# A change to a kernel

A Trainium2 kernel in raw Bass. Each change is traced through the code before it is run; then its result is given, and at the end why.

## The inputs

The reference program's inputs, by name, type and shape:

~~~text
x: float32 [16, 64, 256]
ctx_1024: float32 [16, 256, 256]
L0_xattn_Wq: float32 [256, 256]
L0_xattn_Wk: float32 [256, 256]
L0_xattn_Wv: float32 [256, 256]
L0_xattn_Wo: float32 [256, 256]
L0_xattn_pre_g: float32 [256]
L0_xattn_pre_b: float32 [256]
L0_xattn_ln_g: float32 [256]
L0_xattn_ln_b: float32 [256]
L0_attn_W_qkv: float32 [256, 768]
L0_attn_b_qkv: float32 [768]
L0_attn_W_out: float32 [256, 256]
L0_attn_b_out: float32 [256]
L0_ffn_Wg: float32 [256, 8]
L0_ffn_W1: float32 [8, 256, 1024]
L0_ffn_b1: float32 [8, 1024]
L0_ffn_W2: float32 [8, 1024, 256]
L0_ffn_b2: float32 [8, 256]
~~~

## The kernel

This version passes the check below. Parts that the changes do not touch are left out, as marked.

~~~python
import numpy as np
import concourse.bass as bass
from concourse import mybir
from contextlib import ExitStack
FP32 = mybir.dt.float32
ALU = mybir.AluOpType
ACT = mybir.ActivationFunctionType
AX = mybir.AxisListType
P = 128
B, SQ, D = 16, 64, 256
SK = 256
PAIRS = B // 2
DK = D // P
XH, XD = 8, 32
EPS = 1e-5
CLIP = 10000.0
XSCALE = 1.0 / 16.0
E, FF, CAP = 8, 1024, 256
NT = PAIRS
AH, AD = 16, 16
# ... lines 21 to 26 stand in the diff
SHIFTS = [26, 22, 18, 14, 10, 6, 2, 0]
ROUTE = {name: k + 1 for k, name in enumerate(
    ("lead", "gt_bf", "eq_bf", "eqok", "sel_bf", "slot"))}
SW_ALL = 16 * 6
ACONST = 22
FCONST = 1
def build(nc, t, h_dram, out):
    ctx = ExitStack()
    with ctx:
        def sb(name, shape, dt=FP32):
            return ctx.enter_context(nc.sbuf_tensor(name, shape, dt))
        def sem(name):
            return ctx.enter_context(nc.semaphore(name))
        def at_least(engine, s, value, start=0):
            if not isinstance(value, int) or value > 0:
                engine.wait_ge(s, value + start)
# ... lines 43 to 56 stand in the diff
        shared = sb("shared", [P, 8, 1024])
        ctxT = [shared[:, u, :].rearrange("p (c n) -> p c n", c=DK) for u in range(2)]
        ctxN = [shared[:, 2 + u, :].rearrange("p (k n) -> p k n", k=4) for u in range(2)]
        zN = [shared[:, 4 + u, :].rearrange("p (k n) -> p k n", k=4) for u in range(2)]
        c_stats = sb("c_stats", [P, 4, 6])
        c_mv = sb("c_mv", [P, 4, 2])
        c_negmean = sb("c_negmean", [P, 4])
        c_veps = sb("c_veps", [P, 4])
        c_rstd = sb("c_rstd", [P, 4])
        zT = shared[:, 6, :].rearrange("p (c n) -> p c n", c=DK)
# ... lines 67 to 78 stand in the diff
        o_negmean, o_veps, o_rstd = sb("o_negmean", [P, 1]), sb("o_veps", [P, 1]), sb("o_rstd", [P, 1])
        zo, ong, on = sb("zo", [P, D]), sb("ong", [P, D]), sb("on", [P, D])
        onT = sb("onT", [P, DK, P])
        sw = sb("sw", [P, 3, DK, D])
        swo = sb("swo", [P, DK, D])
        bqk = sb("bqk", [P, 2, 2])
        bv, bo = sb("bv", [P, D]), sb("bo", [P, D])
# ... lines 86 to 101 stand in the diff
        f_stats, f_mv = sb("f_stats", [P, 6]), sb("f_mv", [P, 2])
        f_negmean, f_veps, f_rstd = sb("f_negmean", [P, 1]), sb("f_veps", [P, 1]), sb("f_rstd", [P, 1])
        hh = [sb(f"hh{u}", [P, D]) for u in range(2)]
        hT = sb("hT", [P, DK, P])
        wg = sb("wg", [P, DK, E])
        wg_rep = sb("wg_rep", [P, DK, E, 16])
        gate = sb("gate", [P, NT, E])
# ... lines 109 to 113 left out
        base = [sb(f"base{u}", [P, 1], I32) for u in range(2)]
# ... lines 115 to 119 left out
        lead_rows = sb("lead_rows", [P, E])
        lead = sb("lead", [P, E])
        eqok = sb("eqok", [P, NT, E])
        gt_bf, eq_bf, sel_bf = (sb(n, [P, NT, E], BF16) for n in ("gt_bf", "eq_bf", "sel_bf"))
        slot = sb("slot", [P, NT, E])
        slot_ids = sb("slot_ids", [P, CAP], BF16)
        info = sb("info", [P, E, NT, 5], BF16)
        g_rest, g_rest2 = sb("g_rest", [P, NT, E]), sb("g_rest2", [P, NT, E])
        hot = sb("hot", [P, NT, CAP], BF16)
        found = sb("found", [P, 2, 5])
        token = [sb(f"token{u}", [P, 2]) for u in range(2)]
        g_part = sb("g_part", [P, 2])
        g_slot = [sb(f"g_slot{u}", [P, 2]) for u in range(2)]
# ... lines 133 to 144 stand in the diff
        R = [bank[2], bank[3]]
        PT = [bank[4], bank[5]]
        O = bank[6][:, 0:XH * (XD + 1)].rearrange("p (h e) -> p h e", h=XH)
        wv_in, w_in, x0_in, x_in = sem("wv_in"), sem("w_in"), sem("x0_in"), sem("x_in")
        ctxT_in = [sem(f"ctxT_in{u}") for u in range(2)]
        ctxN_in = [sem(f"ctxN_in{u}") for u in range(2)]
        const_set = sem("const_set")
        bdq_zero = sem("bdq_zero")
        x_mv_set, x_rr_set = sem("x_mv_set"), sem("x_rr_set")
        max_step, stat_step, o_step, x_step, p_step = (sem(n) for n in ("max_step", "stat_step", "o_step", "x_step", "p_step"))
        cstat_set, z_set, zq_set = sem("cstat_set"), sem("z_set"), sem("zq_set")
        v_mm, zT_mm, zqT_mm, k_mm, q_mm = sem("v_mm"), sem("zT_mm"), sem("zqT_mm"), sem("k_mm"), sem("q_mm")
        v_set, zTa_set, zTv_set, zqT_set, k_set, q_set = sem("v_set"), sem("zTa_set"), sem("zTv_set"), sem("zqT_set"), sem("k_set"), sem("q_set")
        s_mm, nmx_set, nlo_set, exp_set, elo_set, guard_set = (sem(n) for n in ("s_mm", "nmx_set", "nlo_set", "exp_set", "elo_set", "guard_set"))
        pT_mm, pT_setv, pT_seta, pv_mm, o_set, ostat_set = (sem(n) for n in ("pT_mm", "pT_setv", "pT_seta", "pv_mm", "o_set", "ostat_set"))
        ro_set, zo_set, on_set, xb_set = sem("ro_set"), sem("zo_set"), sem("on_set"), sem("xb_set")
        onT_mm, onT_set, wo_mm, wo_set = sem("onT_mm"), sem("onT_set"), sem("wo_mm"), sem("wo_set")
        out_done = sem("out_done")
        on_step, mh_set, x_chain = sem("on_step"), sem("mh_set"), sem("x_chain")
        sw_in = sem("sw_in")
        aconst_set = sem("aconst_set")
        gelu_set = sem("gelu_set")
        a_step, ar_set, z1_set, x2b_set = sem("a_step"), sem("ar_set"), sem("z1_set"), sem("x2b_set")
        z1T_mm, z1T_set, qk_mm, sqT_set, bdk_set, av_mm, av_set = (sem(n) for n in (
            "z1T_mm", "z1T_set", "qk_mm", "sqT_set", "bdk_set", "av_mm", "av_set"))
        as_mm, amax_step, aexp_set, apT_mm, apT_set, apv_mm, ao_step = (sem(n) for n in (
            "as_mm", "amax_step", "aexp_set", "apT_mm", "apT_set", "apv_mm", "ao_step"))
        aoT_mm, aoT_set, ap_mm, x3_step, fr_set, h_set, hT_mm, hT_set, lg_mm, lg_set = (sem(n) for n in (
            "aoT_mm", "aoT_set", "ap_mm", "x3_step", "fr_set", "h_set", "hT_mm", "hT_set", "lg_mm", "lg_set"))
        x3_out = [sem(f"x3_out{u}") for u in range(2)]
        h_out = [sem(f"h_out{u}") for u in range(2)]
# ... lines 176 to 181 stand in the diff
        hot_set, found_mm, found_step, exT_mm, exT_set = (sem(n) for n in (
            "hot_set", "found_mm", "found_step", "exT_mm", "exT_set"))
# ... lines 184 to 190 stand in the diff
        passed, half_set = sem("passed"), sem("half_set")
        block = ctx.enter_context(nc.Block())
        def schedule(step, loop, after={}):
            for n in range(2):
                step(n, n % 2, n + 1, True, n > 0, True, False)
                after.get(n, lambda: None)()
            with loop(1, 3) as i:
                step(2 * i, 0, i + 1, True, True, True, True)
                step(2 * i + 1, 1, i + 2, True, True, True, True)
            after.get(NT - 3, lambda: None)()
            for n in range(NT - 2, NT):
                step(n, n % 2, (n + 1) // 2 + 1, n < NT - 1, True, False, True)
                after.get(n, lambda: None)()
        @block.sync
        def _(sp):
            for s in (*x3_out, *h_out):
                sp.sem_inc(s, 16)
            def load_pair(m, u):
# ... lines 209 to 211 left out
                else:
                    src_T = t["ctxT"][:, bass.ds(m * 512, 512)]
                    src_N = t["ctx"][bass.ds(m * 512, 512), :]
                at_least(sp, z_set, m - 1)
                alone(sp)
                sp.dma_start(ctxN[u][:, :, :], src_N.rearrange("(k p) d -> p k d", p=P)).then_inc(ctxN_in[u], 16)
                at_least(sp, v_mm, 2 * (m - 1))
                alone(sp)
                sp.dma_start(ctxT[u][:, :, :], src_T.rearrange("(c p) n -> p c n", p=P)).then_inc(ctxT_in[u], 16)
            x_pairs = t["x"].rearrange("(b p) d -> p b d", p=P)
            sp.dma_start(x[:, 0:1, :], x_pairs[:, 0:1, :]).then_inc(x0_in, 16)
            sp.dma_start(wv[:, :, :], t["wv"].rearrange("(c p) n -> p c n", p=P)).then_inc(wv_in, 16)
            load_pair(0, 0)
            sp.dma_start(x[:, 1:PAIRS, :], x_pairs[:, 1:PAIRS, :]).then_inc(x_in, 16)
            for w, n in ((wk, "wk"), (wq, "wq"), (wo, "wo")):
                sp.dma_start(w[:, :, :], t[n].rearrange("(c p) n -> p c n", p=P)).then_inc(w_in, 16)
            for w, n in ((preg, "preg"), (preb, "preb")):
                sp.dma_start(w[:, :], t[n]).then_inc(w_in, 16)
            for w, n in ((lng, "lng"), (lnb, "lnb")):
                sp.dma_start(w[:, :], t[n].rearrange("(a n) -> a n", a=1).to_broadcast([P, D])).then_inc(w_in, 16)
            load_pair(1, 1)
            with sp.Fori(0, 3) as i:
                load_pair(2 * i + 2, 0)
                load_pair(2 * i + 3, 1)
            sp.dma_start(sw[:, :, :, :], t["sw"].rearrange("w (c p) n -> p w c n", p=P)).then_inc(sw_in, 16)
            sp.dma_start(swo[:, :, :], t["swo"].rearrange("(c p) n -> p c n", p=P)).then_inc(sw_in, 16)
            sp.dma_start(wg[:, :, :], t["wg"].rearrange("(c p) n -> p c n", p=P)).then_inc(sw_in, 16)
            sp.dma_start(bqk[:, :, :], t["bqk"]).then_inc(sw_in, 16)
            for w, n in ((bv, "bv"), (bo, "bo")):
# ... lines 241 to 251 stand in the diff
            with sp.Fori(0, NT // 2) as i:
                for u in range(2):
                    n = 2 * i + u
                    sp.wait_ge(x3_step, 4 * n + 1)
                    alone(sp)
                    sp.dma_start(out[bass.ds(n * P, P), :], x3[u][:, :]).then_inc(x3_out[u], 16)
                    sp.wait_ge(h_set, n + 1)
                    alone(sp)
                    sp.dma_start(h_dram[bass.ds(n * P, P), :], hh[u][:, :]).then_inc(h_out[u], 16)
            with sp.Fori(1, 4) as i:
                load_expert(2 * i, 0)
                load_expert(2 * i + 1, 1)
            for q in range(2):
                sp.wait_ge(y_out[q], 16 * E)
        W_ALL = 16 * 7
        @block.tensor
        def _(pe):
            pe.sem_inc(onT_mm, 1)
            mm, tr = nc.tensor.matmul, nc.tensor.transpose
            def keys_values(m, u, half):
                for k in range(2):
                    kt = 2 * half + k
                    for c in range(DK):
                        last = mm(R[half][:, k * D:(k + 1) * D], ctxT[u][:, c, kt * P:(kt + 1) * P], wv[:, c, :],
# ... lines 276 to 288 left out
            def key_project(m, g):
# ... lines 290 to 292 left out
                for c in range(DK):
                    last = mm(R[g][:, :], wk[:, c, g * P:(g + 1) * P], zT[:, c, :], start=(c == 0), stop=(c == DK - 1))
                last.then_inc(k_mm, 1)
            def query_project(m, post):
                pe.wait_ge(zqT_set, m + 1)
                if post:
                    pe.wait_ge(onT_set, m - 1)
                for g in range(2):
                    for c in range(DK):
                        last = mm(X[:, g * P:(g + 1) * P], wq[:, c, g * P:(g + 1) * P], zqT[:, c, :], start=(c == 0), stop=(c == DK - 1))
# ... lines 303 to 308 left out
            def out_project(n, to):
                pe.wait_ge(onT_set, n + 1)
                for c in range(DK):
                    last = mm(to[:, 0:D], onT[:, c, :], wo[:, c, :], start=(c == 0), stop=(c == DK - 1))
                last.then_inc(wo_mm, 1)
            def scores(n, p):
                at_least(pe, max_step, 12 * n + 3 * p - 5)
                for j in range(2):
                    h = 2 * p + j
                    for b in range(2):
                        last = mm(S[p % 2][64 * b:64 * b + 64, j * SK:(j + 1) * SK],
                                  bdq[:, h // 4, h % 4, 64 * b:64 * b + 64], kT[:, h // 4, b * SK:(b + 1) * SK],
# ... lines 321 to 355 left out
            def xattn_step(n, u, load, proj, post, ahead, second):
# ... lines 357 to 361 left out
                if proj:
# ... lines 363 to 365 left out
                    pe.wait_ge(ctxT_in[w], 16 * load)
# ... lines 367 to 437 left out
            def ao_transpose(n):
# ... lines 439 to 441 left out
                else:
                    pe.wait_ge(x3_step, 4 * n - 3)
# ... lines 444 to 478 left out
            def attn_step(n, u, load, proj, post, ahead, second):
# ... lines 480 to 488 left out
                if second:
# ... lines 490 to 494 left out
                if post:
                    ao_project(n - 1)
                pe.wait_ge(av_set, n + 1)
                at_least(pe, ao_step, 2 * n)
                if second:
# ... lines 500 to 509 left out
            schedule(xattn_step, pe.Fori)
            schedule(attn_step, pe.Fori, {0: xattn_last, 1: lambda: pe.wait_ge(wg_set, 1)})
            attn_last()
            pe.wait_ge(fconst_set, FCONST)
            for k in range(len(SHIFTS)):
                pe.wait_ge(search_step, 3 * k + 2)
                mm(X[:, 0:1], group1[:, :], enough[:, :], start=True, stop=True).then_inc(votes_mm, 1)
# ... lines 517 to 522 left out
            mm(X[:, 0:E], ones_f[:, :], lead[:, :], start=True, stop=True).then_inc(lim_mm, 1)
            def marked(to, marks, start, stop):
                mm(to, upto_bf[:, :], marks[:, :, :], start=start, stop=False)
                for k in range(NT - 1):
                    last = mm(to[:, (k + 1) * E:NT * E], ones_bf[:, :],
                              marks[:, k:k + 1, :].to_broadcast([P, NT - 1 - k, E]), start=False,
# ... lines 529 to 531 left out
            for k in range(NT):
                mm(R[0][:, 0:NT * E], ones_bf[:, :], gt_bf[:, k:k + 1, :].to_broadcast([P, NT, E]),
                   start=(k == 0), stop=False)
            pe.wait_ge(route_step, ROUTE["eq_bf"])
            marked(R[0][:, 0:NT * E], eq_bf, False, True).then_inc(tie_mm, 1)
            pe.wait_ge(route_step, ROUTE["sel_bf"])
            marked(R[1][:, 0:NT * E], sel_bf, True, True).then_inc(slot_mm, 1)
            def slots(e):
                pe.wait_ge(hot_set, e + 1)
                at_least(pe, found_step, 4 * e - 3)
                for q in range(2):
                    for k in range(NT):
                        last = mm(X[:, 8 * q:8 * q + 5], hot[:, k, q * P:(q + 1) * P],
                                  info[:, bass.ds(e, 1), k, :], start=(k == 0), stop=(k == NT - 1))
                last.then_inc(found_mm, 1)
            def ex_transpose(e, u, turn):
                for q in range(2):
                    pe.wait_ge(ex_in[u][q], 16 * turn)
                    for c in range(DK):
                        last = tr(bank[6][:, c * CAP + q * P:c * CAP + (q + 1) * P], ex[u][q][:, c * P:(c + 1) * P],
                                  ident[:, :])
                last.then_inc(exT_mm, 1)
# ... lines 554 to 577 stand in the diff
                up(e, u, range(2, 8))
                down(e, u, 0)
                if more:
                    ex_transpose(e + 1, 1 - u, turn + u)
                down(e, u, 1)
# ... lines 583 to 585 left out
            schedule(ffn_step, pe.Fori)
        @block.vector
        def _(dve):
            dve.sem_inc(lg_set, 1)
            v = nc.vector
            def link(ins, s, value, apart=False):
                ins.then_inc(s, 1)
                dve.wait_ge(s, value)
                if apart:
                    alone(dve)
            def ctx_stats(m, u, load):
                dve.wait_ge(ctxN_in[u], 16 * load)
                at_least(dve, z_set, m)
                for k in range(4):
                    last = v.bn_stats(c_stats[:, k, :], ctxN[u][:, k, :])
                link(last, stat_step, 2 * m + 1, True)
                for k in range(4):
                    last = v.bn_aggr(c_mv[:, k, :], c_stats[:, k, :])
                link(last, stat_step, 2 * m + 2)
                v.tensor_scalar(c_negmean[:, :], c_mv[:, :, 0], -1.0, None, ALU.mult)
                v.tensor_scalar(c_veps[:, :], c_mv[:, :, 1], EPS, None, ALU.add).then_inc(cstat_set, 1)
            def query(m):
                at_least(dve, zqT_mm, m)
                v.tensor_scalar(zq[:, :], x[:, bass.ds(m, 1), :], x_negmean[:, bass.ds(m, 1)], x_rr[:, bass.ds(m, 1)],
# ... lines 610 to 613 left out
            def evac_q(m):
                dve.wait_ge(q_mm, m + 1)
                for j in range(4):
                    last = v.tensor_copy(bdq[32 * j:32 * j + 32, :, j, :],
                                         X[32 * j:32 * j + 32, 0:D].rearrange("p (g n) -> p g n", g=2))
                last.then_inc(q_set, 1)
            def row_max(n, p):
                dve.wait_ge(s_mm, 4 * n + p + 1)
                h = slice(2 * p, 2 * p + 2)
                link(v.tensor_scalar(prob[:, h, :], S[p % 2][:, :].rearrange("p (j k) -> p j k", j=2),
                                     CLIP / XSCALE, -CLIP / XSCALE, ALU.min, ALU.max), max_step, 12 * n + 3 * p + 1)
                link(v.reduce_max(mx[:, h], prob[:, h, :], AX.X), max_step, 12 * n + 3 * p + 2)
                v.tensor_scalar(nmx[:, h], mx[:, h], -XSCALE, None, ALU.mult).then_inc(max_step, 1)
            def evac_probT(n, p):
                dve.wait_ge(pT_mm, 4 * n + p + 1)
                v.tensor_copy(probT[:, 2 * p:2 * p + 2, :, :],
# ... lines 630 to 636 left out
            def query_stats(first, last_, base_):
                for b in range(first, last_):
                    last = v.bn_stats(x_stats[:, b, :], x[:, b, :])
                link(last, x_step, base_ + 1)
                for b in range(first, last_):
                    last = v.bn_aggr(x_mv[:, b, :], x_stats[:, b, :])
                link(last, x_step, base_ + 2)
                pairs = slice(first, last_)
                v.tensor_scalar(x_negmean[:, pairs], x_mv[:, pairs, 0], -1.0, None, ALU.mult)
                v.tensor_scalar(x_v[:, pairs], x_mv[:, pairs, 1], EPS, None, ALU.add).then_inc(x_step, 1)
# ... lines 647 to 710 left out
            def attn_max(n, g):
# ... lines 712 to 715 left out
                v.tensor_tensor(aprob[:, hs, :], grid, amx[:, hs, :].to_broadcast([P, 8, SQ]),
                                ALU.subtract).then_inc(amax_step, 1)
# ... lines 718 to 726 left out
            def attn_evac_v(m, u):
                dve.wait_ge(av_mm, m + 1)
                for r in range(2):
                    rows = slice(64 * r, 64 * r + 64)
# ... lines 731 to 736 left out
            def attn_norm(n):
                dve.wait_ge(apv_mm, n + 1)
                link(v.reciprocal(asum[:, :, :], AO[:, :, AD:AD + 1]), ao_step, 2 * n + 1)
                v.tensor_tensor(ao[:, :].rearrange("p (h e) -> p h e", h=AH), AO[:, :, 0:AD],
                                asum[:, :, :].to_broadcast([P, AH, AD]), ALU.mult).then_inc(ao_step, 1)
            def attn_residual(n, u, sent):
# ... lines 743 to 751 left out
                v.tensor_scalar(f_veps[:, :], f_mv[:, 1:2], EPS, None, ALU.add).then_inc(x3_step, 1)
# ... lines 753 to 756 left out
            def keep_logits(n):
                dve.wait_ge(lg_mm, n + 1)
                v.tensor_copy(gate_row[:, bass.ds(n * P, P)], LG).then_inc(lg_set, 1)
            def attn_first():
                v.tensor_copy(wg_rep[:, :, :, :], wg[:, :, :].rearrange("p c (e a) -> p c e a", a=1)
                              .to_broadcast([P, DK, E, 16])).then_inc(wg_set, 1)
# ... lines 763 to 768 left out
            def attn_step(n, u, load, proj, post, ahead, second):
# ... lines 770 to 782 left out
                if post:
                    attn_residual(n - 1, 1 - u, load - 2)
# ... lines 785 to 791 left out
            schedule(xattn_step, dve.Fori)
            z_out(NT - 1)
            schedule(attn_step, dve.Fori, {0: lambda: evac_onT(NT - 1)})
            attn_last()
            dve.wait_ge(gate_set, 3)
            for k, shift in enumerate(SHIFTS):
# ... lines 798 to 800 left out
                link(v.tensor_scalar(over[:, :], gates[:, :], at.bitcast(FP32), None, ALU.is_ge, ALU.add,
                                     accum_out=cnt[:, :]), search_step, 3 * k + 1)
                v.tensor_scalar(enough[:, :], cnt[:, :], CAP - 0.5, None, ALU.is_ge).then_inc(search_step, 1)
# ... lines 804 to 810 left out
                link(ins, search_step, 3 * k + 3)
                if k + 1 < len(SHIFTS):
                    v.tensor_tensor(thr[:, :], older[:, :], delta[:, :], ALU.bitwise_or)
                link(v.tensor_tensor(new[:, :], old[:, :], delta[:, :], ALU.bitwise_or), base_step, k + 1)
                if k == 1:
                    dve.wait_ge(row_mm, 1)
                    for h in range(2):
                        last = v.tensor_copy(
                            gate[:, 4 * h:4 * h + 4, :],
                            S[h][:, :].rearrange("p (t e j) -> p t e j", t=4, e=E)[:, :, :, 0])
                    last.then_inc(gate_col_set, 1)
            least = base[0][:, :].bitcast(FP32)
            def route(ins, name):
                link(ins, route_step, ROUTE[name])
# ... lines 825 to 827 left out
            bound = X[:, 0:E].rearrange("p (a e) -> p a e", a=1).to_broadcast([P, NT, E])
# ... lines 829 to 831 left out
            route(v.scalar_tensor_tensor(eqok[:, :, :], R[0][:, 0:NT * E].rearrange("p (t e) -> p t e", t=NT),
                                         float(CAP), eq_bf[:, :, :], ALU.is_le, ALU.mult), "eqok")
            route(v.tensor_tensor(sel_bf[:, :, :], eqok[:, :, :], gt_bf[:, :, :], ALU.add), "sel_bf")
            dve.wait_ge(slot_mm, 1)
            route(v.tensor_tensor(slot[:, :, :], R[1][:, 0:NT * E].rearrange("p (t e) -> p t e", t=NT),
                                  sel_bf[:, :, :], ALU.mult), "slot")
            def one_hot(e):
                for k in range(NT):
                    last = v.tensor_scalar(hot[:, k, :], slot_ids[:, :], slot[:, k, bass.ds(e, 1)], None, ALU.is_equal)
                last.then_inc(hot_set, 1)
            def find(e, u):
                dve.wait_ge(found_mm, e + 1)
                link(v.tensor_copy(found[:, :, :], X[:, 0:16].rearrange("p (q c) -> p q c", q=2)[:, :, 0:5]),
                     found_step, 4 * e + 1)
                for q in range(2):
                    last = v.tensor_tensor(tok[u][q][:, :], found[:, q, 0:1], found[:, q, 1:2], ALU.add)
                last.then_inc(found_step, 1)
                v.tensor_tensor(token[u][:, :], found[:, :, 0], found[:, :, 1], ALU.add)
                link(v.tensor_tensor(g_part[:, :], found[:, :, 2], found[:, :, 3], ALU.add), found_step, 4 * e + 3)
# ... lines 851 to 857 stand in the diff
                    alone(dve)
                v.tensor_copy(tok_out[u][q][:, :], token[u][:, q:q + 1])
                dve.wait_ge(down_mm, 2 * e + q + 1)
                link(v.tensor_tensor(yb[:, q, :], bank[4 + q][:, 0:D], b2[u][:, :], ALU.add), y_step, 4 * e + 2 * q + 1)
# ... lines 862 to 875 stand in the diff
            one_hot(1)
            evac_exT(0)
            schedule(ffn_step, dve.Fori)
        @block.scalar
        def _(act):
            for s in (wo_set, hT_set):
                act.sem_inc(s, 1)
            a = nc.scalar
            def exps(n, p):
                act.wait_ge(max_step, 12 * n + 3 * p + 3)
                for j in range(2):
                    h = 2 * p + j
                    last = a.activation(prob[:, h, :], prob[:, h, :], ACT.Exp,
                                        bias=nmx[:, h:h + 1], scale=XSCALE)
                last.then_inc(exp_set, 1)
            def evac_v(m, u, half):
                act.wait_ge(v_mm, 2 * m + half + 1)
                at_least(act, pv_mm, m - 1)
                a.copy(v1[u][:, 2 * half:2 * half + 2, :, 0:XD],
                       R[half][:, :].rearrange("p (k h e) -> p k h e", k=2, h=XH)).then_inc(v_set, 1)
            def evac_k(m, g):
                act.wait_ge(k_mm, 2 * m + g + 1)
                a.copy(kT[:, g, :], R[g][:, :]).then_inc(k_set, 1)
            def evac_z(m):
                act.wait_ge(zT_mm, 2 * m + 1)
                a.activation(zT[:, 0, :], R[0][:, :], ACT.Identity, bias=preb[:, 0:1], scale=preg[:, 0:1]).then_inc(zTa_set, 1)
                act.wait_ge(zqT_mm, m + 1)
                for c in range(DK):
                    last = a.activation(zqT[:, c, :], X[:, c * P:(c + 1) * P], ACT.Identity, bias=preb[:, c:c + 1],
                                        scale=preg[:, c:c + 1])
                last.then_inc(zqT_set, 1)
            def evac_probT(n, p):
                act.wait_ge(pT_mm, 4 * n + p + 1)
                a.copy(probT[:, 2 * p:2 * p + 2, :, :],
                       PT[1][:, :].rearrange("p (j k n) -> p j k n", j=2, k=2)).then_inc(pT_seta, 1)
            def evac_wo(n, bank_):
                act.wait_ge(wo_mm, n + 1)
                a.copy(wo_out[:, bass.ds(n, 1), :], bank_[:, 0:D].rearrange("p (a n) -> p a n", a=1)).then_inc(wo_set, 1)
# ... lines 914 to 920 left out
            def xattn_step(n, u, load, proj, post, ahead, second):
# ... lines 922 to 942 left out
                if post:
                    evac_wo(n - 1, R[0] if proj else X)
            def gelus(first, last_):
                act.wait_ge(wo_set, last_ + 1)
                for n in range(first, last_):
                    a.activation(wo_out[:, n, :], wo_out[:, n, :], ACT.Gelu).then_inc(gelu_set, 1)
            def evac_z1T(m):
                act.wait_ge(z1T_mm, m + 1)
                a.copy(z1T[:, :, :], R[0][:, 0:D].rearrange("p (c n) -> p c n", c=DK)).then_inc(z1T_set, 1)
            def evac_sq(m):
                act.wait_ge(qk_mm, m + 1)
                for g in range(2):
                    last = a.activation(sqT[:, g, :], R[1][:, g * P:(g + 1) * P], ACT.Identity, bias=bqk[:, 0, g:g + 1])
                last.then_inc(sqT_set, 1)
            def attn_exp(n, g):
                act.wait_ge(amax_step, 4 * n + 2 * g + 2)
                hs = slice(8 * g, 8 * g + 8)
                a.activation(aprob[:, hs, :], aprob[:, hs, :], ACT.Exp, scale=ASCALE).then_inc(aexp_set, 1)
            def evac_aoT(n):
                act.wait_ge(aoT_mm, n + 1)
                a.copy(aoT[:, :, :], X[:, 0:D].rearrange("p (c n) -> p c n", c=DK)).then_inc(aoT_set, 1)
            def evac_hT(n):
                act.wait_ge(hT_mm, n + 1)
                a.copy(hT[:, :, :], R[1][:, 0:D].rearrange("p (c n) -> p c n", c=DK)).then_inc(hT_set, 1)
            def evac_aprobT(n, g):
                act.wait_ge(apT_mm, 2 * n + g + 1)
                a.copy(aprobT[:, 4 * g:4 * g + 4, :], PT[g][:, :].rearrange("p (k n) -> p k n", k=4)).then_inc(apT_set, 1)
            def attn_step(n, u, load, proj, post, ahead, second):
                if second:
# ... lines 972 to 974 left out
                if post:
# ... lines 976 to 982 left out
            def attn_last():
                act.wait_ge(lg_set, NT - 2 + 1)
                a.activation(gate_row[:, 0:(NT - 2) * P], gate_row[:, 0:(NT - 2) * P], ACT.Sigmoid)
                act.sem_inc(passed, 1)
# ... lines 987 to 990 left out
            schedule(xattn_step, act.Fori, {NT - 3: lambda: gelus(0, 2)})
            gelus(2, NT - 1)
            schedule(attn_step, act.Fori, {0: lambda: evac_wo(NT - 1, X), 1: lambda: gelus(NT - 1, NT)})
# ... lines 994 to 996 left out
            a.activation(gate_row[:, (NT - 2) * P:(NT - 1) * P], gate_row[:, (NT - 2) * P:(NT - 1) * P],
                         ACT.Sigmoid).then_inc(gate_set, 1)
            act.wait_ge(gate_set, 1)
            a.copy(gate_hi[:, 0:(NT - 1) * P], upper[:, 0:(NT - 1) * P])
            act.wait_ge(lg_mm, NT)
# ... lines 1002 to 1014 stand in the diff
            g.memset(minus_half[:, :], -0.5).then_inc(half_set, 1)
            aconst = [0]
            def link(ins, s, value):
                ins.then_inc(s, 1)
                pool.wait_ge(s, value)
            def z_ctx(m, u):
                pool.wait_ge(cstat_set, m + 1)
                link(g.tensor_tensor(c_rstd[:, :], c_veps[:, :], minus_half[:, 0:4], ALU.pow), p_step, m + 1)
                at_least(pool, zT_mm, 2 * m - 2)
                alone(pool)
# ... lines 1025 to 1031 left out
            def norm_out(n):
                pool.wait_ge(zo_set, n + 1)
                at_least(pool, onT_mm, n, 1)
                link(g.tensor_tensor(ong[:, :], zo[:, :], lng[:, :], ALU.mult), on_step, n + 1)
                link(g.tensor_tensor(on[:, :], ong[:, :], lnb[:, :], ALU.add), on_set, n + 1)
                g.tensor_tensor(x_base[:, bass.ds(n, 1), :], x[:, bass.ds(n, 1), :],
                                on[:, :].rearrange("p (a n) -> p a n", a=1), ALU.add).then_inc(xb_set, 1)
            def query_rstd(first, last_, turn):
                pool.wait_ge(x_step, 3 * turn + 3)
                done = 5 * turn
                c = slice(first, last_)
                half = minus_half[:, c]
                link(g.tensor_tensor(x_r[:, c], x_v[:, c], half, ALU.pow), x_chain, done + 1)
                link(g.tensor_tensor(x_rr[:, c], x_r[:, c], x_r[:, c], ALU.mult), x_chain, done + 2)
                link(g.tensor_tensor(x_r2[:, c], x_rr[:, c], x_mv[:, c, 1], ALU.mult), x_chain, done + 3)
                link(g.tensor_scalar(x_rr[:, c], x_r2[:, c], EPS, None, ALU.add), x_chain, done + 4)
                link(g.tensor_tensor(x_r2[:, c], x_rr[:, c], half, ALU.pow), x_chain, done + 5)
                g.tensor_tensor(x_rr[:, c], x_r2[:, c], x_r[:, c], ALU.mult).then_inc(x_rr_set, 1)
            def xattn_first():
# ... lines 1051 to 1057 left out
                g.memset(bdq[:, :, :, :], 0.0).then_inc(const_set, 1)
# ... lines 1059 to 1061 left out
                query_rstd(1, PAIRS, 1)
# ... lines 1063 to 1073 left out
                pick(head_rows[:, :, :], ALU.is_ge, 0, [[-16, 8], [0, SQ]], 1, 0.0)
                pick(head_rows[:, :, :], ALU.is_ge, 15, [[16, 8], [0, SQ]], -1, 0.0)
                fill(causal[:, :, :], 0.0)
                pick(causal[:, :, :], ALU.is_ge, 0, [[0, 8], [-1, SQ]], 1, MASKED)
                fill(rep_id[:, :], 0.0)
                pick(rep_id[:, :].rearrange("p (b q) -> p b q", b=2), ALU.not_equal, 0, [[0, 2], [-1, SQ]], 1, 1.0)
# ... lines 1080 to 1084 left out
                pick(group1[:, :].rearrange("p (e j) -> p e j", e=E), ALU.is_ge, 0, [[-16, E], [0, 16]], 1, 0.0)
                pick(group1[:, :].rearrange("p (e j) -> p e j", e=E), ALU.is_ge, 15, [[16, E], [0, 16]], -1, 0.0)
# ... lines 1087 to 1091 left out
                pick(lead_rows[:, :], ALU.not_equal, 0, [[-16, E]], 1, 1.0)
                g.iota(chan[:, :], [[0, 1]], base=0, channel_multiplier=1)
                g.iota(slot_ids[:, :], [[1, CAP]], base=1, channel_multiplier=0, allow_small_or_imprecise_dtypes=True)
                g.iota(info[:, :, :, 0], [[0, E], [0, NT]], base=0, channel_multiplier=1, allow_small_or_imprecise_dtypes=True)
                g.iota(info[:, :, :, 1], [[0, E], [P, NT]], base=0, channel_multiplier=0,
                       allow_small_or_imprecise_dtypes=True).then_inc(fconst_set, 1)
                assert aconst[0] == ACONST, aconst
            def xattn_step(n, u, load, proj, post, ahead, second):
                if post:
                    rstd_out(n - 1)
                if post:
                    norm_out(n - 1)
                if ahead:
# ... lines 1105 to 1113 left out
            def bias_residual(m):
                g.tensor_tensor(x2b[:, bass.ds(m, 1), :], x2[:, bass.ds(m, 1), :],
                                bo[:, :].rearrange("p (a n) -> p a n", a=1), ALU.add).then_inc(x2b_set, 1)
            def attn_step(n, u, load, proj, post, ahead, second):
                if ahead:
                    link_pow(a_rstd, a_veps, a_step, 4 * n + 12, ar_set)
                    bias_residual(n + 2)
                if post:
                    link_pow(f_rstd, f_veps, x3_step, 4 * n, fr_set)
            def attn_last():
                link_pow(f_rstd, f_veps, x3_step, 4 * NT, fr_set)
            xattn_first()
            schedule(xattn_step, pool.Fori)
            rstd_out(NT - 1)
            norm_out(NT - 1)
            schedule(attn_step, pool.Fori)
            attn_last()
            def part(ins, value):
                link(ins, info_step, value)
# ... lines 1133 to 1135 left out
            part(g.tensor_tensor(g_rest[:, :, :], gate[:, :, :], view[:, :, :, 2], ALU.subtract), 2)
            part(g.tensor_copy(view[:, :, :, 3], g_rest[:, :, :]), 3)
            g.tensor_tensor(view[:, :, :, 4], g_rest[:, :, :], view[:, :, :, 3], ALU.subtract).then_inc(info_set, 1)
            def gather(e, u):
                pool.wait_ge(found_step, 4 * e + 2)
                at_least(pool, exT_mm, e - 1)
                alone(pool)
                for q in range(2):
                    g.indirect_dma_start(ex[u][q][:, :], None, h_dram[:, :],
                                         bass.IndirectOffsetOnAxis(ap=tok[u][q][:, :], axis=0)).then_inc(ex_in[u][q], 16)
            def scatter(e, u):
                for q in range(2):
                    at_least(pool, y_out[q], 16 * e)
                for q in range(2):
                    pool.wait_ge(y_step, 4 * e + 2 * q + 2)
# ... lines 1151 to 1168 stand in the diff
    from concourse import mybir as _mybir
    from concourse.bass_utils import run_bass_kernel_spmd as _run
    a = {k: _np.asarray(v) for k, v in inputs.items()}
    ctx = a["ctx_1024"].reshape(B * SK, D)
    heads = a["L0_attn_W_qkv"].reshape(D, AH, 3, AD)
    head_b = a["L0_attn_b_qkv"].reshape(AH, 3, AD)
    laid = {
        "x": a["x"].reshape(B * SQ, D), "ctx": ctx, "ctxT": ctx.T,
        "wq": a["L0_xattn_Wq"], "wk": a["L0_xattn_Wk"], "wv": a["L0_xattn_Wv"], "wo": a["L0_xattn_Wo"],
# ... lines 1178 to 1182 left out
        "wg": a["L0_ffn_Wg"], "w1": a["L0_ffn_W1"], "w2": a["L0_ffn_W2"],
        "b1": a["L0_ffn_b1"].reshape(E, FC, P).transpose(2, 0, 1), "b2": a["L0_ffn_b2"],
# ... lines 1185 to 1187 left out
    for name, arr in laid.items():
        arr = _np.ascontiguousarray(arr)
        arrays[f"in_{name}"] = arr
        t[name] = nc.dram_tensor(f"in_{name}", arr.shape, _mybir.dt.from_np(arr.dtype), kind="ExternalInput").ap()
    h_dram = nc.dram_tensor("h_dram", (B * SQ, D), FP32, kind="Internal").ap()
    out = nc.dram_tensor("out_0", (B * SQ, D), FP32, kind="ExternalOutput").ap()
    build(nc, t, h_dram, out)
    r = _run(nc, [arrays], core_ids=[0])
    return r.results[0]["out_0"].reshape(B, SQ, D)
~~~

## The check

Each version is built for the chip and then run in the instruction-level simulator with its race detector on. The run must end, and the outputs must be finite and agree with the reference within bounds. A version can fail by a data race, a semaphore race, a deadlock, NaN or inf, wrong values, a read of memory that it has not written, or a refusal by the build. The simulator fills memory that was never written with NaN and refuses most reads of bytes that still belong to an earlier tile.

## Change 1, to the kernel above

~~~diff
--- before.py
+++ after.py
@@ -21,6 +21,7 @@
 ASCALE = 0.25
 MASKED = -1e30
 BF16 = mybir.dt.bfloat16
+F32R = mybir.dt.float32r
 I32 = mybir.dt.int32
 U32 = mybir.dt.uint32
 FC = FF // P
@@ -43,14 +44,21 @@
         def alone(engine):
             engine.sem_inc(passed, 1)
         bank = [ctx.enter_context(nc.psum_tensor(f"bank{i}", [P, 512], FP32)) for i in range(8)]
-        wq, wk, wv, wo = (sb(n, [P, DK, D]) for n in ("wq", "wk", "wv", "wo"))
         preg, preb = sb("preg", [P, DK]), sb("preb", [P, DK])
         lng, lnb = sb("lng", [P, D]), sb("lnb", [P, D])
         ident = sb("ident", [P, P])
         minus_half = sb("minus_half", [P, 8])
-        x = sb("x", [P, PAIRS, D])
-        x_base = sb("x_base", [P, PAIRS, D])
-        wo_out = sb("wo_out", [P, PAIRS, D])
+        with ExitStack() as early:
+            def first(name, shape):
+                return early.enter_context(nc.sbuf_tensor(name, shape, FP32))
+            arena = first("arena", [P, 9, 2048])
+            wq, wk, wv, wo = (first(n, [P, DK, D]) for n in ("wq", "wk", "wv", "wo"))
+            bdq = first("bdq", [P, 2, 4, P])
+        w1_h, w1_l, w2_h, w2_l = ([sb(f"w{k}_{u}", [P, c, 2048 // c], F32R) for u in range(2)]
+                                  for k, c in (("1_h", DK), ("1_l", DK), ("2_h", FC), ("2_l", FC)))
+        hid = sb("hid", [P, FC, CAP])
+        hid_h, hid_l = (sb(n, [P, FC, CAP], F32R) for n in ("hid_h", "hid_l"))
+        x, x_base, wo_out = (arena[:, k, :].rearrange("p (n d) -> p n d", n=PAIRS) for k in range(3))
         x_stats, x_mv = sb("x_stats", [P, PAIRS, 6]), sb("x_mv", [P, PAIRS, 2])
         x_r2 = sb("x_r2", [P, PAIRS])
         x_negmean, x_r, x_v, x_rr = (sb(n, [P, PAIRS]) for n in ("x_negmean", "x_r", "x_v", "x_rr"))
@@ -67,12 +75,11 @@
         zq = sb("zq", [P, D])
         zqT = sb("zqT", [P, DK, P])
         kT = shared[:, 7, :].rearrange("p (c n) -> p c n", c=2)
-        bdq = sb("bdq", [P, 2, 4, P])
         v1 = [sb(f"v1_{u}", [P, 4, XH, XD + 1]) for u in range(2)]
         mx, tmx, nmx = sb("mx", [P, XH]), sb("tmx", [P, XH]), sb("nmx", [P, XH])
         nlo, elo = sb("nlo", [P, XH]), sb("elo", [P, XH])
-        prob = sb("prob", [P, XH, SK])
-        probT = sb("probT", [P, XH, 2, P])
+        prob = arena[:, 5, :].rearrange("p (h k) -> p h k", h=XH)
+        probT = arena[:, 6, :].rearrange("p (h k n) -> p h k n", h=XH, k=2)
         rsum = sb("rsum", [P, XH, 1])
         o_n = sb("o_n", [P, D])
         o_stats, o_mv = sb("o_stats", [P, 6]), sb("o_mv", [P, 2])
@@ -86,16 +93,16 @@
         head_rows = sb("head_rows", [P, 8, SQ])
         causal = sb("causal", [P, 8, SQ], BF16)
         rep_id = sb("rep_id", [P, P], BF16)
-        x2, x2b = sb("x2", [P, NT, D]), sb("x2b", [P, NT, D])
+        x2, x2b = (arena[:, k, :].rearrange("p (n d) -> p n d", n=NT) for k in (3, 4))
         a_stats, a_mv = sb("a_stats", [P, 6]), sb("a_mv", [P, 2])
         a_negmean, a_veps, a_rstd = sb("a_negmean", [P, 1]), sb("a_veps", [P, 1]), sb("a_rstd", [P, 1])
         z1, z1T = sb("z1", [P, D]), sb("z1T", [P, DK, P])
         sqT = sb("sqT", [P, 2, P])
-        bdk = sb("bdk", [P, 2, 2, 8, SQ])
+        bdk = arena[:, 7, :].rearrange("p (g b h k) -> p g b h k", g=2, b=2, h=8)
         vbd = [sb(f"vbd{u}", [P, 2, 8, 2, AD + 1]) for u in range(2)]
         amx = sb("amx", [P, AH, 1])
-        aprob = sb("aprob", [P, AH, SQ])
-        aprobT = sb("aprobT", [P, 8, P])
+        aprob = arena[:, 8, 0:1024].rearrange("p (h k) -> p h k", h=AH)
+        aprobT = arena[:, 8, 1024:2048].rearrange("p (k n) -> p k n", k=8)
         asum = sb("asum", [P, AH, 1])
         ao, aoT = sb("ao", [P, D]), sb("aoT", [P, DK, P])
         x3 = [sb(f"x3_{u}", [P, D]) for u in range(2)]
@@ -133,12 +140,11 @@
         tok = [[sb(f"tok{u}_{q}", [P, 1], U32) for q in range(2)] for u in range(2)]
         tok_out = [[sb(f"tok_out{u}_{q}", [P, 1], U32) for q in range(2)] for u in range(2)]
         ex = [[sb(f"ex{u}_{q}", [P, D]) for q in range(2)] for u in range(2)]
-        exT = sb("exT", [P, DK, CAP])
+        exT_h, exT_l = (sb(n, [P, DK, CAP], F32R) for n in ("exT_h", "exT_l"))
         w1 = [shared[:, 4 * u:4 * u + 2, :].rearrange("p c n -> p (c n)").rearrange("p (c n) -> p c n", c=DK) for u in range(2)]
         w2 = [shared[:, 4 * u + 2:4 * u + 4, :].rearrange("p c n -> p (c n)").rearrange("p (c n) -> p c n", c=FC) for u in range(2)]
         b1 = sb("b1", [P, E, FC])
         b2 = [sb(f"b2_{u}", [P, D]) for u in range(2)]
-        hid = sb("hid", [P, FC, CAP])
         yb = sb("yb", [P, 2, D])
         y = [[sb(f"y{u}_{q}", [P, D]) for q in range(2)] for u in range(2)]
         S = [bank[0], bank[1]]
@@ -176,6 +182,9 @@
         fconst_set, shift_step = sem("fconst_set"), sem("shift_step")
         b1_in = sem("b1_in")
         w_ffn_in = [sem(f"w_ffn_in{u}") for u in range(2)]
+        b2_in = [sem(f"b2_in{u}") for u in range(2)]
+        w1h_set, w1l_set, w2h_set, w2l_set, hidh_set, hidl_set, exh_set = (sem(n) for n in (
+            "w1h_set", "w1l_set", "w2h_set", "w2l_set", "hidh_set", "hidl_set", "exh_set"))
         gate_set, row_mm, wg_set, base_step = sem("gate_set"), sem("row_mm"), sem("wg_set"), sem("base_step")
         search_step, votes_mm = sem("search_step"), sem("votes_mm")
         route_step, lim_mm, tie_mm, slot_mm, info_set = sem("route_step"), sem("lim_mm"), sem("tie_mm"), sem("slot_mm"), sem("info_set")
@@ -184,7 +193,7 @@
         ex_in = [[sem(f"ex_in{u}_{q}") for q in range(2)] for u in range(2)]
         y_out = [sem(f"y_out{q}") for q in range(2)]
         gate_col_set, info_step, zero_set = sem("gate_col_set"), sem("info_step"), sem("zero_set")
-        up_mm, hid_set, down_mm, y_step = (sem(n) for n in ("up_mm", "hid_set", "down_mm", "y_step"))
+        up_mm, down_mm, y_step = (sem(n) for n in ("up_mm", "down_mm", "y_step"))
         AO = bank[6][:, 0:AH * (AD + 1)].rearrange("p (h e) -> p h e", h=AH)
         LG = bank[6][:, 3 * P:4 * P]
         X = bank[7]
@@ -241,11 +250,15 @@
                 sp.dma_start(w[:, :], t[n].rearrange("(a n) -> a n", a=1).to_broadcast([P, D])).then_inc(sw_in, 16)
             sp.dma_start(b1[:, :, :], t["b1"]).then_inc(b1_in, 16)
             def load_expert(e, u):
+                at_least(sp, w1l_set, e - 1)
+                alone(sp)
+                sp.dma_start(w1[u][:, :, :], t["w1"][bass.ds(e, 1), :, :].rearrange("a (c p) n -> p (a c) n", p=P)).then_inc(w_ffn_in[u], 16)
+                at_least(sp, w2l_set, e - 1)
+                alone(sp)
+                sp.dma_start(w2[u][:, :, :], t["w2"][bass.ds(e, 1), :, :].rearrange("a (c p) n -> p (a c) n", p=P)).then_inc(w_ffn_in[u], 16)
                 at_least(sp, y_step, 4 * (e - 1))
                 alone(sp)
-                sp.dma_start(w1[u][:, :, :], t["w1"][bass.ds(e, 1), :, :].rearrange("a (c p) n -> p (a c) n", p=P)).then_inc(w_ffn_in[u], 16)
-                sp.dma_start(w2[u][:, :, :], t["w2"][bass.ds(e, 1), :, :].rearrange("a (c p) n -> p (a c) n", p=P)).then_inc(w_ffn_in[u], 16)
-                sp.dma_start(b2[u][:, :], t["b2"][bass.ds(e, 1), :].to_broadcast([P, D])).then_inc(w_ffn_in[u], 16)
+                sp.dma_start(b2[u][:, :], t["b2"][bass.ds(e, 1), :].to_broadcast([P, D])).then_inc(b2_in[u], 16)
             sp.wait_ge(pv_mm, NT)
             load_expert(0, 0)
             load_expert(1, 1)
@@ -554,24 +567,31 @@
             def up(e, u, fs):
                 for f in fs:
                     if f % 2 == 0:
-                        at_least(pe, hid_set, 8 * e - 6 + f)
+                        at_least(pe, hidh_set, FC // 2 * (e - 1) + f // 2 + 1)
+                    to = bank[f // 2][:, (f % 2) * CAP:(f % 2 + 1) * CAP]
+                    cols = slice(f * P, (f + 1) * P)
                     for c in range(DK):
-                        last = mm(bank[f // 2][:, (f % 2) * CAP:(f % 2 + 1) * CAP], w1[u][:, c, f * P:(f + 1) * P],
-                                  exT[:, c, :], start=(c == 0), stop=(c == DK - 1))
+                        mm(to, w1_h[u][:, c, cols], exT_h[:, c, :], start=(c == 0), stop=False)
+                        mm(to, w1_h[u][:, c, cols], exT_l[:, c, :], start=False, stop=False)
+                        last = mm(to, w1_l[u][:, c, cols], exT_h[:, c, :], start=False, stop=(c == DK - 1))
                     if f % 2 == 1:
                         last.then_inc(up_mm, 1)
             def down(e, u, q):
                 at_least(pe, y_step, 4 * e - 3 + 2 * q)
+                pe.wait_ge(w2l_set, e + 1)
+                to = bank[4 + q][:, 0:D]
+                cols = slice(q * P, (q + 1) * P)
                 for f in range(FC):
-                    if q == 0:
-                        pe.wait_ge(hid_set, FC * e + f + 1)
-                    last = mm(bank[4 + q][:, 0:D], hid[:, f, q * P:(q + 1) * P], w2[u][:, f, :],
-                              start=(f == 0), stop=(f == FC - 1))
+                    if q == 0 and f % 2 == 0:
+                        pe.wait_ge(hidl_set, FC // 2 * e + f // 2 + 1)
+                    mm(to, hid_h[:, f, cols], w2_h[u][:, f, :], start=(f == 0), stop=False)
+                    mm(to, hid_h[:, f, cols], w2_l[u][:, f, :], start=False, stop=False)
+                    last = mm(to, hid_l[:, f, cols], w2_h[u][:, f, :], start=False, stop=(f == FC - 1))
                 last.then_inc(down_mm, 1)
             def ffn_step(e, u, load, more, post, ahead, second):
                 turn = load - u
                 pe.wait_ge(exT_set, e + 1)
-                pe.wait_ge(w_ffn_in[u], 48 * turn)
+                pe.wait_ge(w1l_set, e + 1)
                 up(e, u, range(0, 2))
                 if more:
                     slots(e + 1)
@@ -851,7 +871,21 @@
                 v.tensor_tensor(g_slot[u][:, :], g_part[:, :], found[:, :, 4], ALU.add).then_inc(found_step, 1)
             def evac_exT(e):
                 dve.wait_ge(exT_mm, e + 1)
-                v.tensor_copy(exT[:, :, :], bank[6][:, :].rearrange("p (c n) -> p c n", c=DK)).then_inc(exT_set, 1)
+                rows = bank[6][:, :].rearrange("p (c n) -> p c n", c=DK)
+                link(v.tensor_copy(exT_h[:, :, :], rows), exh_set, e + 1)
+                v.tensor_tensor(exT_l[:, :, :], rows, exT_h[:, :, :].bitcast(FP32), ALU.subtract).then_inc(exT_set, 1)
+            def hid_low(e, pairs):
+                for k in pairs:
+                    dve.wait_ge(hidh_set, FC // 2 * e + k + 1)
+                    fs = slice(2 * k, 2 * k + 2)
+                    v.tensor_tensor(hid_l[:, fs, :], hid[:, fs, :], hid_h[:, fs, :].bitcast(FP32),
+                                    ALU.subtract).then_inc(hidl_set, 1)
+            def w1_high(e, u, turn):
+                dve.wait_ge(w_ffn_in[u], 32 * turn)
+                v.tensor_copy(w1_h[u][:, :, :], w1[u][:, :, :]).then_inc(w1h_set, 1)
+            def w2_low(e, u):
+                dve.wait_ge(w2h_set, e + 1)
+                v.tensor_tensor(w2_l[u][:, :, :], w2[u][:, :, :], w2_h[u][:, :, :].bitcast(FP32), ALU.subtract).then_inc(w2l_set, 1)
             def expert_out(e, u, q):
                 at_least(dve, y_out[q], 16 * (e - 1))
                 if not isinstance(e, int) or e > 1:
@@ -862,14 +896,20 @@
                 v.tensor_scalar(y[u][q][:, :], yb[:, q, :], g_slot[u][:, q:q + 1], None, ALU.mult).then_inc(y_step, 1)
             def ffn_step(e, u, load, more, post, ahead, second):
                 if more:
+                    w1_high(e + 1, 1 - u, load)
+                hid_low(e, (0, 1))
+                if more:
                     find(e + 1, 1 - u)
                 if ahead:
                     one_hot(e + 2)
-                dve.wait_ge(w_ffn_in[u], 48 * (load - u))
+                hid_low(e, (2, 3))
+                dve.wait_ge(b2_in[u], 16 * (load - u))
                 expert_out(e, u, 0)
                 if more:
                     evac_exT(e + 1)
                 expert_out(e, u, 1)
+                if more:
+                    w2_low(e + 1, 1 - u)
             one_hot(0)
             dve.wait_ge(info_set, 1)
             find(0, 0)
@@ -1002,13 +1042,25 @@
             a.activation(gate_row[:, (NT - 1) * P:NT * P], LG, ACT.Sigmoid).then_inc(gate_set, 1)
             act.wait_ge(gate_set, 2)
             a.copy(gate_hi[:, (NT - 1) * P:NT * P], upper[:, (NT - 1) * P:NT * P]).then_inc(gate_set, 1)
+            act.wait_ge(x3_step, 4 * NT)
+            act.wait_ge(w_ffn_in[0], 32)
+            a.copy(w1_h[0][:, :, :], w1[0][:, :, :]).then_inc(w1h_set, 1)
+            a.copy(w2_h[0][:, :, :], w2[0][:, :, :]).then_inc(w2h_set, 1)
             act.wait_ge(b1_in, 16)
-            with act.Fori(0, E) as e:
+            def ffn_step(e, u, load, more, post, ahead, second):
                 for f in range(FC):
                     if f % 2 == 0:
                         act.wait_ge(up_mm, 4 * e + f // 2 + 1)
-                    a.activation(hid[:, f, :], bank[f // 2][:, (f % 2) * CAP:(f % 2 + 1) * CAP], ACT.Gelu,
-                                 bias=b1[:, bass.ds(e, 1), f]).then_inc(hid_set, 1)
+                    features = bank[f // 2][:, (f % 2) * CAP:(f % 2 + 1) * CAP]
+                    bias = b1[:, bass.ds(e, 1), f]
+                    a.activation(hid[:, f, :], features, ACT.Gelu, bias=bias)
+                    last = a.activation(hid_h[:, f, :], features, ACT.Gelu, bias=bias)
+                    if f % 2 == 1:
+                        last.then_inc(hidh_set, 1)
+                if more:
+                    act.wait_ge(w_ffn_in[1 - u], 32 * load)
+                    a.copy(w2_h[1 - u][:, :, :], w2[1 - u][:, :, :]).then_inc(w2h_set, 1)
+            schedule(ffn_step, act.Fori)
         @block.gpsimd
         def _(pool):
             g = nc.gpsimd
@@ -1151,18 +1203,27 @@
                     alone(pool)
                     g.indirect_dma_start(out[:, :], bass.IndirectOffsetOnAxis(ap=tok_out[u][q][:, :], axis=0), y[u][q][:, :],
                                          None, compute_op=ALU.add).then_inc(y_out[q], 16)
+            def w1_low(e, u, quarters):
+                pool.wait_ge(w1h_set, e + 1)
+                for k in quarters:
+                    cols = slice(k * FF // 4, (k + 1) * FF // 4)
+                    last = g.tensor_tensor(w1_l[u][:, :, cols], w1[u][:, :, cols], w1_h[u][:, :, cols].bitcast(FP32),
+                                           ALU.subtract)
+                return last
+            w1_low(0, 0, range(4)).then_inc(w1l_set, 1)
+            pool.wait_ge(w2h_set, 1)
+            g.tensor_tensor(w2_l[0][:, :, :], w2[0][:, :, :], w2_h[0][:, :, :].bitcast(FP32), ALU.subtract).then_inc(w2l_set, 1)
             for u in range(2):
                 pool.wait_ge(h_out[u], 16 * NT // 2 + 16)
                 pool.wait_ge(x3_out[u], 16 * NT // 2 + 16)
             gather(0, 0)
-            gather(1, 1)
-            scatter(0, 0)
-            with pool.Fori(0, 3) as i:
-                gather(2 * i + 2, 0)
-                scatter(2 * i + 1, 1)
-                gather(2 * i + 3, 1)
-                scatter(2 * i + 2, 0)
-            scatter(7, 1)
+            def ffn_step(e, u, load, more, post, ahead, second):
+                if more:
+                    w1_low(e + 1, 1 - u, (0, 1))
+                    gather(e + 1, 1 - u)
+                    w1_low(e + 1, 1 - u, (2, 3)).then_inc(w1l_set, 1)
+                scatter(e, u)
+            schedule(ffn_step, pool.Fori)
 def kernel(**inputs):
     import numpy as _np
     import concourse.bacc as _bacc
~~~

### Trace

1. The hunks in order.
- F32R is added.
- `arena` [P,9,2048], `wq..wo` and `bdq` move into an inner `ExitStack`. After it closes, `w1_h..w2_l`, `hid`, `hid_h` and `hid_l` are allocated.
- `x, x_base, wo_out, x2, x2b, prob, probT, bdk, aprob, aprobT` become arena views.
- `exT` splits into `exT_h/exT_l`.
- Semaphores: `b2_in` and seven `*_set` are added; `hid_set` goes.
- `load_expert` gets three separate waits.
- PE: three matmuls per product in `up` and `down`, with new waits.
- DVE: `exT_l`, `hid_low`, `w1_high`, `w2_low`.
- ACT: copies for expert 0, two Gelus per feature, a `w2_h` copy.
- Pool: `w1_low`, the first `w2_l`, and a scheduled gather/scatter.

2. Space and layout, bytes per partition. The inner stack takes 9*8192 + 4*2048 + 4096 = 86016. The reused range takes eight 8192 weights plus three 8192 `hid` tensors = 90112, and later tensors start above both. About 94 KiB of separate tensors goes and 92 KiB comes back, so there is no growth.
With stack allocation the overlays are: `w1_h[0]` on `x`, `w1_h[1]` on `x_base`, `w1_l[0]` on `wo_out`, `w1_l[1]` on `x2`, `w2_h[0]` on `x2b`, `w2_h[1]` on `prob`, `w2_l[0]` on `probT`, `w2_l[1]` on `bdk`, `hid` on `aprob/aprobT`, `hid_h` on `wq..wo`, `hid_l` on `bdq` plus 4 KiB beyond. View shapes: `probT` 8*2*128 = 2048, `bdk` 2*2*8*64 = 2048, `aprob` 16*64 = 1024. All fit.

3. Can a new tensor overwrite an old one still in use? ACT runs `act.wait_ge(x3_step, 4 * NT)` = 32, the last increment of the final `attn_residual` (`f_veps`). That residual depends on the final attention projection, hence on `apv`, on `x2b` and on all of cross attention.
ACT then writes `w1_h[0]` and `w2_h[0]`. Pool's `w1_l[0]` waits `w1h_set` 1 and its `w2_l[0]` waits `w2h_set` 1, both from ACT after that wait. DVE's `w1_h[1]` follows `evac_exT(0)`, which follows Pool's gather(0), which follows `w1_low(0, ...)`. `hid` and `hid_h` are written after `up_mm`, behind all PE reads of `aprobT` and `wq`. `hid_l` waits `hidh_set`. Closed.

4. Operand legality. The matmuls pair F32R with F32R, and every F32R tensor is written by an instruction whose output is F32R: copy, activation, tensor_tensor. `exT_l` has one PSUM input, `rows`, and one SBUF input, within the one-PSUM-input limit of the Trainium skill's PSUM page. Pool's subtract touches SBUF only. Widths are 256 columns, half a bank. Bitcasts keep 4 bytes. The skill does not say how float32r rounds in GpSimd; high plus low covers the value to within rounding of the small part.

5. `up` in PSUM. Pair f=0,1 goes to bank 0, and 6,7 to bank 3. The f=1 group's start clears the bank's bits, but f=0's group has ended by then, so its data stays. The wait `FC // 2 * (e - 1) + f // 2 + 1` at e=0 gives -3..0, all skipped. At e=1 it gives 1..4, at e=7 25..28. `hidh_set` rises once per pair, on the second Gelu of odd f, after all four reads of that bank; ACT is strict FIFO. No bank conflict.

6. `hid` reuse. `hid_low(e,k)` waits 4e+k+1, which covers both features. `down(e,0)` waits `hidl_set` 4e+1..4e+4 before its reads, and `down(e,1)` follows. ACT overwrites `hid` for e+1 after `up_mm` of e+1, issued behind `down(e,1)`; matmuls complete in program order. `hid_l` is rewritten after that `hidh_set`. Ordered.

7. `exT_h/l`. `exh_set` orders the high part before the subtract. `evac_exT(e+1)` waits `exT_mm` e+2, whose transposes follow `up(e, ..., range(2, 8))`. `exT_set` comes after both reads of bank 6, and PE waits it before the next `ex_transpose`. Closed.

8. Weight buffers at e=3, u=1. DVE writes `w1_h[0]` for expert 4; the last reader, `up` of expert 2, finished before `down_mm` 6, which DVE met in step 2. Pool's `w1_low(2)` read finished before PE's `w1l_set` 3. Pool writes `w1_l[0]` after `w1h_set` 5. ACT writes `w2_h[0]` after the last `up_mm` of expert 3, which PE issues after `down(2,1)`. DVE writes `w2_l[0]` after `down_mm` 8. Raw `w1[0]` is reloaded for expert 4 on `w1l_set` 3 (experts 0..2 split) and `w2[0]` on `w2l_set` 3, and ACT's read precedes that through `w2h_set`. `b2` waits `y_step` 12. All ordered.

9. Load counts. Two DMAs per expert give 32 each. At n=0, load 1: `w_ffn_in[1]` 32 for expert 1. At n=1, load 2: `w_ffn_in[0]` 64 for expert 2. At n=6, load 4: `w_ffn_in[1]` 128 for expert 7. `b2_in` at n=7 is 16*(5-1) = 64. Right.

10. Is any wait ambiguous? `w1h_set` has two incrementers: ACT for expert 0, DVE after. DVE's first follows gather(0), which follows Pool's wait for 1. `w2l_set` goes from Pool to DVE; DVE's first follows `down_mm` 1, so it follows PE's wait for 1.
ACT's wait `w_ffn_in[1]` 32 in step 0 is less tight: the `w1` load of expert 3 can be issued (`y_step` 4, `w1l_set` 2) without passing ACT's wait. It is issued only after DVE saw the full 32, which Pool then saw through `w1h_set` and SP through `w1l_set`. So its increments never help reach 32, and the Trainium skill's warning about two in-flight DMAs filling one count does not bite. The printed `at_least(dve, y_out[q], 16 * (e - 1))` has the same shape: scatter(e-1) is issued once Pool saw 16(e-1), while DVE's own wait may lag.

11. Deadlock, step e. PE does `up` pair 0, then `slots(e+1)`, which waits `hot_set` e+2 (`one_hot(e+1)`, issued in step e-1 or the preamble) and `found_step` 4e+1 (`find(e)`). So DVE's `hid_low(0,1)` ahead of `find(e+1)` does not block PE. Pool's `w1_low(e+1)` needs only `w1_high`, first in DVE's step. gather(e+1) needs `find(e+1)`, and scatter(e) follows. `evac_exT(e+1)` sits between the two `expert_out`, and `ex_transpose` sits between the two `down`. `w2_low(e+1)` needs `w2h_set` e+2, from ACT's step e after its Gelus. SP's `b2(e)` waits expert e-2's output, and `w1(e+1)` is wanted in DVE step e, after that. At e=7 `more` is false everywhere, and Pool ends on scatter(7). No cycle.

12. Removed waits. `hid_set` had its readers in `up` and `down`; both are replaced. PE's and DVE's 48-count waits become `w1l_set`, `w2l_set` and `b2_in`. No reader of `exT` remains in the printed lines.

13. Weighing. No fault stands. The riskiest new access is the reuse of the arena by the split weights, closed by `act.wait_ge(x3_step, 4 * NT)` and the `w1h_set`/`w2h_set` chains from it. What risk remains is the detector's view of ACT's lagging `w_ffn_in` wait and a builder rule on F32R. The forecast is a pass.

Verdict before the run: it passes the check (chance of passing: 79 in 100).

### Result

The version passed the check.

## Why change 1 passed

A near version was refused by the build:

~~~text
AssertionError: ran out of SBUF while allocating tensor yb (dt.float32[128, 2, 256]); need 2048B, have 928B (base=228416, top=229344)
  line 1256, in kernel: build(nc, t, h_dram, out)
  line 148, in build: yb = sb("yb", [P, 2, D])
  line 38, in sb: return ctx.enter_context(nc.sbuf_tensor(name, shape, dt))
~~~

From that version to this one (the hunks that bear on the fault; 2 others are left out):

~~~diff
--- before.py
+++ after.py
@@ -72,5 +76,4 @@
         zqT = sb("zqT", [P, DK, P])
         kT = shared[:, 7, :].rearrange("p (c n) -> p c n", c=2)
-        bdq = sb("bdq", [P, 2, 4, P])
         v1 = [sb(f"v1_{u}", [P, 4, XH, XD + 1]) for u in range(2)]
         mx, tmx, nmx = sb("mx", [P, XH]), sb("tmx", [P, XH]), sb("nmx", [P, XH])
@@ -143,7 +146,4 @@
         b1 = sb("b1", [P, E, FC])
         b2 = [sb(f"b2_{u}", [P, D]) for u in range(2)]
-        hid_h = sb("hid_h", [P, FC, CAP], F32R)
-        hid = sb("hid", [P, FC, CAP])
-        hid_l = hid_low_part
         yb = sb("yb", [P, 2, D])
         y = [[sb(f"y{u}_{q}", [P, D]) for q in range(2)] for u in range(2)]
@@ -194,5 +194,5 @@
         y_out = [sem(f"y_out{q}") for q in range(2)]
         gate_col_set, info_step, zero_set = sem("gate_col_set"), sem("info_step"), sem("zero_set")
-        up_mm, hid_set, down_mm, y_step = (sem(n) for n in ("up_mm", "hid_set", "down_mm", "y_step"))
+        up_mm, down_mm, y_step = (sem(n) for n in ("up_mm", "down_mm", "y_step"))
         AO = bank[6][:, 0:AH * (AD + 1)].rearrange("p (h e) -> p h e", h=AH)
         LG = bank[6][:, 3 * P:4 * P]
@@ -568,5 +568,5 @@
                 for f in fs:
                     if f % 2 == 0:
-                        at_least(pe, hid_set, 8 * e - 6 + f)
+                        at_least(pe, hidh_set, FC // 2 * (e - 1) + f // 2 + 1)
                     to = bank[f // 2][:, (f % 2) * CAP:(f % 2 + 1) * CAP]
                     cols = slice(f * P, (f + 1) * P)
~~~

The easiest break is space, then the reuse that buys it.

The near version's first allocation hunk is left out above; its printed lines show `bdq`, `hid_h` and `hid` allocated with the later tensors, and the sum here takes only `arena` as scoped. The 73728 bytes of `arena` are then refilled exactly by eight 8192-byte weights and `hid_l`, while `wq..wo` (8192), `bdq` (4096), `hid_h` and `hid` (16384) stood outside: 102400 bytes in all. The message reads `need 2048B, have 928B` at `yb`.

The passing version puts `wq..wo` and `bdq` inside `early`, 86016 bytes, and lays eleven 8192-byte tensors over them, so the region costs 90112. That is 12288 less. `yb` and `y` then end at 228416 - 12288 + 6144 = 222272, under `top=229344`. The deciding rule, the build's space limit, comes from the message.

The reuse is sound because ACT runs `act.wait_ge(x3_step, 4 * NT)` before it writes `w1_h[0]` and `w2_h[0]`. Pool's writes wait on `w1h_set` or `w2h_set`. DVE's writes of `hid_l` and `w2_l` wait on `hidh_set` and `w2h_set`; its `w1_high` waits only on `w_ffn_in`, but its first call follows `evac_exT(0)`, which stands behind Pool's `w1_low(0, 0, range(4))`. `hid_h`, now on `wq..wo`, is written only after `up_mm`.

The near version's `up` still waited with `at_least(pe, hid_set, 8 * e - 6 + f)`; the build stopped at `yb`, so the effect of that difference was never run.

On a chip. No chip run of this version is shown, and a pass in the simulator leaves that open.

The trace in hindsight. The forecast was right. Steps 2 and 3 decided it: the 86016, 90112, 94 KiB and 92 KiB sums recount correctly, and the overlay list matches the allocation order. Step 2 compared the change with the kernel before it and formed no total against the limit.

Step 3 rests partly on left-out lines: the bodies of `attn_residual` and `attn_last`, and the first `ex_transpose`. Step 11's preamble order is likewise partly unprinted.

The result settles, for the build and simulator only, step 13's doubts about the lagging `w_ffn_in` wait and the F32R operands.

To carry over. When late tensors are laid over a closed allocation scope, sum both generations and everything left outside, then find the one wait that puts each new tensor's first write after the old tensors' last access.
